# A change to a kernel

A Trainium2 kernel in raw Bass. Each change is traced through the code before it is run; then its result is given, and at the end why.

## The inputs

From the reference program:

~~~python
kernel_name = 'mk_hybrid_d1_jaxref_r8_982b76'
~~~

The reference program's inputs, by name, type and shape:

~~~text
L0_attn_a_x: float32 [4, 512, 128]
L0_attn_a_Wq: float32 [128, 128]
L0_attn_a_bq: float32 [128]
L0_attn_a_Wk: float32 [128, 128]
L0_attn_a_bk: float32 [128]
L0_attn_a_Wv: float32 [128, 128]
L0_attn_a_bv: float32 [128]
L0_attn_a_Wo: float32 [128, 128]
L0_attn_a_bo: float32 [128]
L0_attn_b_norm_g: float32 [128]
L0_attn_b_norm_b: float32 [128]
L0_attn_b_Wconcept: float32 [128, 128]
L0_attn_b_bconcept: float32 [128]
L0_attn_b_Wcg: float32 [128, 128]
L0_attn_b_bcg: float32 [128]
L0_attn_b_Wfg: float32 [64, 128]
L0_attn_b_bfg: float32 [64]
L0_attn_b_Wtg: float32 [1, 128]
L0_attn_b_btg: float32 [1]
L0_attn_b_Wband: float32 [4, 128]
L0_attn_b_bband: float32 [4]
L0_attn_b_Wsp: float32 [128, 128]
L0_attn_b_freq_importance: float32 [64]
L0_attn_b_log_decay: float32 [64]
L0_attn_b_frequencies: float32 [64]
L0_attn_b_dt: float32 [64]
L0_attn_b_Wgate: float32 [128, 128]
L0_attn_b_bgate: float32 [128]
L0_attn_b_Wfs: float32 [128, 128]
L0_attn_b_output_scale: float32 [1]
L0_attn_b_norm2_g: float32 [128]
L0_attn_b_norm2_b: float32 [128]
L0_attn_b_W1: float32 [512, 128]
L0_attn_b_b1: float32 [512]
L0_attn_b_W2: float32 [128, 512]
L0_attn_b_b2: float32 [128]
L0_ffn_W1: float32 [8, 512, 128]
L0_ffn_W2: float32 [8, 128, 512]
L0_ffn_Wr: float32 [8, 128]
~~~

## The kernel

This version passes the check below. Parts that the changes do not touch are left out, as marked.

~~~python
import math
from contextlib import ExitStack
import concourse.bass as bass
import numpy as np
from concourse import mybir
ALU = mybir.AluOpType
ACT = mybir.ActivationFunctionType
AX = mybir.AxisListType
F32 = mybir.dt.float32
BF16 = mybir.dt.bfloat16
I32 = mybir.dt.int32
U32 = mybir.dt.uint32
P = 128
B, S, D = 4, 512, 128
NT = B * S // P
# ... lines 16 to 18 left out
NE, DFF = 8, 512
FT = DFF // P
NSLOT = (2 * NT * P + NE * (P - 1)) // P
GT = TPB
NG = NT // GT
def full_tiles(groups):
    return max(0, -(-(2 * groups * GT * P - NE * (P - 1)) // P))
STAGE_GROUPS = (NG - 2, NG - 1, NG)
FIRST = (0, full_tiles(NG - 2), full_tiles(NG - 1), NSLOT)
STAGES = len(STAGE_GROUPS)
REGION = B * S + P
MW_PIECES = 4
ROW = D + 1
# ... lines 32 to 45 left out
    def __init__(self, engine, semaphore, base=0):
        self.engine, self.semaphore, self.count, self.base = engine, semaphore, 0, base
# ... lines 48 to 61 left out
    def sem(name):
        made.append(nc.alloc_semaphore(f"{tag}_{name}"))
        return made[-1]
    ctx.callback(clear)
    return sem
def bc(ap, n, at):
    shape = list(ap.shape)
    return ap.unsqueeze(at).to_broadcast(shape[:at] + [n] + shape[at:])
# ... lines 70 to 74 left out
def over_slot_tiles(engine, step, steps=NSLOT + 3, begin=0):
    for i in range(begin, UNROLLED):
        step(i, i % 4)
    with engine.Fori(UNROLLED, LOOPED, 4) as i:
        for u in range(4):
            step(i + u, u)
    for i in range(LOOPED, steps):
        step(i, i % 4)
class Router:
    def __init__(self, nc, ctx, c, mw, pads, xs_dram, s_weights):
        def sb(name, shape, dt=F32):
            return ctx.enter_context(nc.sbuf_tensor(f"r_{name}", shape, dt))
# ... lines 87 to 91 left out
        self.rows = sb("rows", [P, 2, NT, ROW])
# ... lines 93 to 100 left out
        self.before = sb("before", [P, NT + 1, NE], BF16)
        self.pos = sb("pos", [P, NT, NE])
        self.mine = sb("mine", [P, NT, 2, NE])
        self.slot = sb("slot", [P, NT, 2])
# ... lines 105 to 121 left out
    def begin(self, sem, x, bank_t, bank_r, bank_n):
# ... lines 123 to 134 left out
        self.s_lg, self.s_lgc = sem("logits"), sem("logits_copied")
        self.s_ch = sem("chosen")
        self.s_rank = sem("ranks")
        self.s_total = sem("totals")
        self.s_gap = sem("gap")
        self.s_egap = sem("exp_gap")
        self.s_gate = sem("expert_gates")
        self.s_slot = sem("slots")
# ... lines 143 to 149 stand in the diff
        self.chain.did(dve.memset(self.taken[:, :], 0.0))
        self.chain.did(dve.memset(self.reached[:, 0:1], 0.0))
        self.chain.link(dve.memset(self.before[:, 0, :], 0.0))
    def moments(self, dve, g, tiles=range(GT)):
# ... lines 154 to 161 left out
    def rescale(self, dve, g, tiles=range(GT)):
        dve.wait_ge(self.s_rstd, g + 1)
        for t in tiles:
            n = g * GT + t
            dve.tensor_scalar(self.rows[:, 0, n, 0:D], self.x[:, n, :], self.mv[:, n, 0:1], self.rstd[:, n:n + 1],
                              ALU.subtract, ALU.mult).then_inc(self.s_xn, 1)
    def normalize(self, dve, g):
        self.rescale(dve, g)
    def highest(self, dve, g, src, k):
        ch, ts = self.chain, slice(g * GT, (g + 1) * GT)
        work, top = self.work[:, ts, :], self.top[:, k, ts]
        ch.link(dve.tensor_reduce(top, src[:, ts, :], AX.X, ALU.max))
        ch.link(dve.tensor_tensor(work, src[:, ts, :], bc(top, NE, 2), ALU.is_equal))
        ch.link(dve.tensor_tensor(work, work, bc(self.c["falling"][:, :], GT, 1), ALU.mult))
    def first_of(self, dve, g, k):
        ch, ts = self.chain, slice(g * GT, (g + 1) * GT)
        work, first = self.work[:, ts, :], self.first[:, ts]
        ch.link(dve.tensor_reduce(first, work, AX.X, ALU.max))
        ch.link(dve.tensor_tensor(self.oh[:, k, ts, :], work, bc(first, NE, 2), ALU.is_equal))
    def choice(self, dve, g, part):
        ch, ts = self.chain, slice(g * GT, (g + 1) * GT)
        if part == 0:
# ... lines 184 to 187 left out
        elif part == 1:
# ... lines 189 to 191 left out
        elif part == 2:
# ... lines 193 to 205 left out
    def first_choice(self, dve, g):
        self.choice(dve, g, 0)
        self.choice(dve, g, 1)
    def second_choice(self, dve, g):
        self.choice(dve, g, 2)
        self.choice(dve, g, 3)
# ... lines 212 to 215 left out
    def slots(self, dve, g):
        ch, ts = self.chain, slice(g * GT, (g + 1) * GT)
        dve.wait_ge(self.s_rank, g + 1)
        ch.link(dve.tensor_tensor(self.pos[:, ts, :], self.rank_sums(g).rearrange("p (t e) -> p t e", e=NE),
                                  bc(self.c["region"][:, :], GT, 1), ALU.add))
        for k in range(2):
            ch.did(dve.tensor_tensor(self.mine[:, ts, k, :], self.oh[:, k, ts, :], self.pos[:, ts, :], ALU.mult))
        ch.settle()
        ch.link(dve.tensor_reduce(self.slot[:, ts, :], self.mine[:, ts, :, :], AX.X, ALU.add))
        dve.tensor_copy(self.sloti[:, ts, :], self.slot[:, ts, :]).then_inc(self.s_slot, 1)
    def plan(self, dve, s):
# ... lines 227 to 266 left out
    def inverse_root(self, pool, g):
        ts = slice(g * GT, (g + 1) * GT)
        pool.wait_ge(self.s_mv, (g + 1) * GT)
        pool.tensor_scalar(self.std[:, ts], self.mv[:, ts, 1], EPS, None, ALU.add).then_inc(self.s_var, 1)
        pool.wait_ge(self.s_var, g + 1)
        pool.tensor_tensor(self.rstd[:, ts], self.std[:, ts], self.c["minus_half"][:, 0, :], ALU.pow).then_inc(self.s_rstd, 1)
    def copies(self, act, g):
        self.copy_T(act, g)
        self.copy_rows(act, g)
    def copy_T(self, act, g):
        act.wait_ge(self.s_t, g + 1)
        if g:
            act.wait_ge(self.s_lg, g)
        act.activation(self.xnT[:, :], self.bank_t(g), ACT.Copy).then_inc(self.s_tc, 1)
    def copy_logits(self, act, g):
        act.wait_ge(self.s_lg, g + 1)
        act.activation(self.lg[:, g * GT:(g + 1) * GT, :].rearrange("p t e -> p (t e)"), self.logit_sums(g),
                       ACT.Copy).then_inc(self.s_lgc, 1)
    def copy_rows(self, act, g):
        act.wait_ge(self.s_xn, (g + 1) * GT)
        act.activation(self.rows[:, 1, g * GT:(g + 1) * GT, 0:D], self.rows[:, 0, g * GT:(g + 1) * GT, 0:D],
# ... lines 288 to 291 left out
    def transposes(self, pe, g):
        pe.wait_ge(self.s_xn, GT * g + GT)
        if g:
            pe.wait_ge(self.s_tc, g)
        for t in range(GT):
            mm = pe.transpose(self.bank_t(g)[:, t * P:(t + 1) * P], self.rows[:, 0, GT * g + t, 0:D],
                              self.c["ident"][:, :])
        mm.then_inc(self.s_t, 1)
    def logits(self, pe, g):
        pe.wait_ge(self.s_weights, 16)
        pe.wait_ge(self.s_tc, g + 1)
        if g:
            pe.wait_ge(self.s_slot, g)
        for t in range(GT):
            mm = pe.matmul(self.logit_sums(g)[:, t * NE:(t + 1) * NE], self.xnT[:, t * P:(t + 1) * P],
                           self.mw["wr"][:, :], start=True, stop=True)
        mm.then_inc(self.s_lg, 1)
    def ranks(self, pe, g):
        flat = lambda a: a.rearrange("p a b -> p (a b)")
        pe.wait_ge(self.s_ch, g + 1)
        pe.matmul(self.rank_sums(g), self.c["before_bf"][:, :], flat(self.chosen[:, g * GT:(g + 1) * GT, :]),
                  start=True, stop=False)
        pe.matmul(self.rank_sums(g), self.c["ones_bf"][:, :], flat(self.before[:, g * GT:(g + 1) * GT, :]),
                  start=False, stop=True).then_inc(self.s_rank, 1)
    def totals(self, pe, s):
        pe.wait_ge(self.s_slot, STAGE_GROUPS[s])
        if s:
            pe.wait_ge(self.s_off, 2 * s)
        pe.matmul(self.total_sums(s), self.c["ones_bf"][:, :], self.before[:, STAGE_GROUPS[s] * GT, :], start=True,
# ... lines 321 to 327 left out
        sp.dma_start(self.xs_dram[NE * REGION:NE * REGION + NE * P, :],
                     self.pad_rows[NE * P:2 * NE * P, :]).then_inc(self.s_pad, 16)
# ... lines 330 to 336 stand in the diff
                         self.c["row_number"][:, :]).then_inc(self.s_number, 1)
        pool.wait_ge(self.s_number, 1)
    def scatter(self, pool, g, k, tiles=range(GT)):
        pool.wait_ge(self.s_slot, g + 1)
        if k:
            pool.wait_ge(self.s_copy, g + 1)
        else:
            pool.wait_ge(self.s_xn, (g + 1) * GT)
# ... lines 345 to 351 stand in the diff
    def __init__(self, ps, x, c, mw, router, xs_dram, ys_dram, s_weights):
        self.ps, self.x, self.c, self.mw, self.router = ps, x, c, mw, router
        self.xs_dram, self.ys_dram, self.s_weights = xs_dram, ys_dram, s_weights
    def begin(self, sem, buffers, staged):
# ... lines 356 to 370 left out
        self.s_res = [[sem(f"results_loaded{k}_{g}") for g in range(NG)] for k in range(2)]
# ... lines 372 to 383 left out
    def vector(self, dve, i, u):
        j = i
        if active(j):
            if isinstance(j, int) and j == 0:
                dve.wait_ge(self.s_weights, 16 * 2 * MW_PIECES)
            self.planned(dve, j)
            w = dve.value_load(self.router.eoff[0:1, bass.ds(j, 1)], min_val=0, max_val=(NE - 1) * DFF)
            if later(j, 2):
                dve.wait_ge(self.s_m1, j - 1)
            dve.tensor_copy(self.w1[:, u % 2, :], self.mw["w1"][:, bass.ds(w, DFF)]).then_inc(self.s_w1, 1)
        j = i - 1
        if active(j):
            q = (u - 1) % 4
            if later(j, 4):
                dve.wait_ge(self.s_y, (j - 3) * 2)
            dve.wait_ge(self.s_x, j + 1)
            dve.tensor_copy(self.target[:, q:q + 1], self.xg[:, q, D:ROW]).then_inc(self.s_tgt, 1)
        j = i - 3
        if active(j):
            q = (u - 3) % 4
            if later(j, 4):
                dve.wait_ge(self.s_st[q], (j - q) * 4)
            dve.wait_ge(self.s_tgt, j + 1)
            dve.tensor_copy(self.targeti[:, q:q + 1], self.target[:, q:q + 1]).then_inc(self.s_y, 1)
            dve.wait_ge(self.s_m2, j + 1)
            dve.tensor_copy(self.y[:, q, :], self.psY(u + 1)).then_inc(self.s_y, 1)
# ... lines 410 to 422 left out
    def tensor(self, pe, i, u):
        j = i
        if active(j):
            if isinstance(j, int) and j == 0:
                pe.wait_ge(self.s_weights, 16 * 2 * MW_PIECES)
            pe.wait_ge(self.s_xg[u], (j - u) * 4 + 16)
            if later(j, 1):
                pe.wait_ge(self.s_xc, j)
            pe.transpose(self.psX(), self.xg[:, u, 0:D], self.c["ident"][:, :]).then_inc(self.s_x, 1)
        j = i - 1
        if active(j):
            pe.wait_ge(self.s_xc, j + 1)
            pe.wait_ge(self.s_w1, j + 1)
            if later(j, 2):
                pe.wait_ge(self.s_h, j - 1)
            for f in range(FT):
                mm = pe.matmul(self.psH(u + 1)[:, f * P:(f + 1) * P], self.w1[:, (u + 1) % 2, f * P:(f + 1) * P],
                               self.xgT[:, (u + 1) % 2, :], start=True, stop=True)
            mm.then_inc(self.s_m1, 1)
        j = i - 2
        if active(j):
            self.planned(pe, j)
            w = pe.value_load(self.router.eoff[0:1, bass.ds(j, 1)], min_val=0, max_val=(NE - 1) * DFF)
            pe.wait_ge(self.s_h, j + 1)
            if later(j, 2):
                pe.wait_ge(self.s_y, (j - 1) * 2)
            for f in range(FT):
                mm = pe.matmul(self.psY(u), self.hT[:, u % 2, f * P:(f + 1) * P],
                               self.mw["w2"][:, bass.ds(w + f * P, P)], start=(f == 0), stop=(f == FT - 1))
            mm.then_inc(self.s_m2, 1)
# ... lines 453 to 489 left out
    def store(self, sp, out):
# ... lines 491 to 493 left out
        sp.wait_ge(self.s_stored, 16 * NG)
def last_experts(nc, experts, out):
    with ExitStack() as ctx:
        sem = phase_semaphores(nc, ctx, "moe1")
        experts.begin(sem, {k: ctx.enter_context(nc.sbuf_tensor(f"moe1_{k}", shape, dt))
# ... lines 499 to 522 left out
NH, DH = 16, 8
HG = 4
UNITS = B * NH // HG
GROUPS = NH // HG
MROW = 9 * DH
KROWS = MROW + 2
SLOTS = 7
# ... lines 530 to 532 left out
def attention(nc, ps, x, x_rows, c, consts, att, parts_dram, router, turns, experts, store, load_moe_weights, load_ssm_weights):
    with ExitStack() as ctx:
        def sb(name, shape, dt=F32):
            return ctx.enter_context(nc.sbuf_tensor(f"at_{name}", shape, dt))
        sem = phase_semaphores(nc, ctx, "at")
        w = {k: sb(f"w_{k}", list(v.shape)) for k, v in att.items()}
        hats = sb("hats", [P, 2, SLOTS, HG, S], BF16)
        hatq, hatk = hats[:, 0, :, :, :], hats[:, 1, :, :, :]
# ... lines 541 to 545 left out
        mT = sb("mT", [2 * HG, S], BF16)
        oT_more = sb("oT_more", [P, S])
        oT = lambda u: oT_more if u % 5 == 4 else w["rotary"][:, u % 5, :]
        rden = sb("rden", [P, NH])
# ... lines 550 to 563 left out
        part = carve(6 * S).bitcast(BF16).rearrange("p (a k i t) -> p a k i t", a=2, k=2, i=3)
# ... lines 565 to 570 left out
        s_mv, s_std, s_xn, s_t, s_xc = sem("moments"), sem("std"), sem("xn"), sem("xnT_psum"), sem("xnT_copied")
        s_pr, s_rot, s_v = sem("projected"), sem("rotated"), sem("values")
        s_full, s_p0, s_r1, s_p1, s_p2 = (sem(f"split{k}") for k in range(5))
        s_store = [sem(f"parts_stored{b}") for b in range(B)]
        s_hat = [sem(f"hat{i}") for i in range(SLOTS)]
# ... lines 576 to 584 left out
        router_bank = lambda g: bankM if g < NG - 2 else ps[:, 1, :]
        router.begin(sem, x, router_bank, router_bank, lambda s: router_bank(STAGE_GROUPS[s] - 1))
        turns.begin(sem)
        turns.later(sem)
        idle = Carver(router.rows[:, :, :, :].rearrange("p k t o -> p (k t o)"))
        angle_temp = idle.take(4 * (TPB + 1) * NF)
        bias_temp = [idle.take(TOK)[0:3, :] for k in range(2)]
        early, late_q, late_k = Carver(vall[:, :, :].rearrange("p t d -> p (t d)")), \
            Carver(hatq[:, FREED, :, :].bitcast(F32).rearrange("p s h t -> p (s h t)")), \
            Carver(hatk[:, FREED, :, :].bitcast(F32).rearrange("p s h t -> p (s h t)"))
        home = {"w1": late_q, "hT": late_q, "ytok": late_k}
        experts.begin(sem, {k: home.get(k, early).make(shape, dt) for k, (shape, dt) in Experts.SHAPES.items()}, staged=True)
# ... lines 597 to 600 left out
        NA, NB_ = len(A_CHUNKS), 10
# ... lines 602 to 604 left out
        def tail_rounds_before(u):
            b, r = u // GROUPS, 0
            if b == 0:
                return 0
# ... lines 609 to 629 stand in the diff
                pe.wait_ge(s_xn, TPB * (b + 1))
                if b >= 2:
# ... lines 632 to 646 left out
                                   w["wv"][:, :], start=True, stop=True)
                mm.then_inc(s_pr, 1)
# ... lines 649 to 655 stand in the diff
                    pe.matmul(bankA(n)[:, col:col + (t + 1) * P], hatq[0:MROW, slot, h, t * P:(t + 1) * P],
                              hatk[0:MROW, slot, h, 0:(t + 1) * P], start=True, stop=True)
# ... lines 658 to 660 left out
            def b_chunk(u, k):
                n, slot = NB_ * u + k, u % SLOTS
# ... lines 663 to 666 left out
                for h, t, bank, col in B_CHUNKS[k // 2]:
                    if bank == k % 2:
                        mm = pe.matmul(bankB(n)[:, col:col + WIDTH[t]], hatk[0:KROWS, slot, h, t * P:(t + 1) * P],
                                       hatq[0:KROWS, slot, h, t * P:S], start=True, stop=True)
                mm.then_inc(s_b, 1)
            def pv(u, t):
                b, g = u // GROUPS, u % GROUPS
# ... lines 674 to 680 left out
                for h in range(HG):
                    chunk, col = PLACE[h, t]
                    mm = pe.matmul(bankO[32 * h:32 * h + 32, t * P:S], vext[:, t, HG * g + h, :],
# ... lines 684 to 687 left out
            def max_rows(u):
                pe.wait_ge(s_mh, 2 * (u + 1))
                if u:
                    bank_m_read(("rows", u - 1))
                out = bankM.bitcast(BF16)
                for t in range(TPB):
                    mm = pe.transpose(out[0:2 * HG, t * P:(t + 1) * P],
                                      mh[:, t, :, :].rearrange("p i h -> p (i h)"), c["ident_bf"][:, :])
                mm.then_inc(s_mt, 1)
            def bank_m_read(use):
                what, n = use
                pe.wait_ge(*{"rows": (s_mc, n + 1), "tail": (s_tc, n + 1), "transposes": (router.s_tc, n + 1),
                             "logits": (router.s_lgc, n + 1), "ranks": (router.s_slot, n + 1)}[what])
            def tail(b, r):
                last, dst = b == B - 1, tail_bank(b, r)
                if r == 0:
                    pe.wait_ge(s_oc, GROUPS * (b + 1))
# ... lines 705 to 710 left out
                for t in range(TPB):
                    to = dst[:, t * P:(t + 1) * P]
                    if r < 4:
                        mm = pe.transpose(to, oT(GROUPS * b + t)[:, r * P:(r + 1) * P], c["ident"][:, :])
# ... lines 715 to 719 left out
            def route(what, group):
                {"transposes": router.transposes, "logits": router.logits, "ranks": router.ranks,
                 "totals": router.totals}[what](pe, group)
            def unread(bank, n):
                for _ in range(n):
                    pe.matmul(ps[:, bank, :].rearrange("p (k n) -> p k n", n=P), c["ident"][:, :], bc(c["ident"][:, :], TPB, 1),
# ... lines 726 to 740 left out
            for u in range(2):
                for k in range(NA):
# ... lines 743 to 748 left out
                    elif (u, k) > (0, 2):
                        pe.matmul(ps[:, 5, :].rearrange("p (k n) -> p k n", n=P), c["ident_bf"][:, :],
                                  bc(c["ident_bf"][:, :], TPB, 1), start=True, stop=True)
# ... lines 752 to 756 left out
            used = ("rows", 0)
            for u in range(UNITS):
                for j in range(NA):
# ... lines 760 to 766 left out
                    if j == 4 and u + 1 < UNITS:
                        bank_m_read(used)
                        max_rows(u + 1)
                        used = ("rows", u + 1)
                    if j % 2 and (u, k) in TAIL:
                        bank_m_read(used)
                        b, r = TAIL[u, k]
# ... lines 774 to 813 stand in the diff
            def moments(b):
                dve.wait_ge(s_x[b], 16)
# ... lines 816 to 820 left out
            def normalize(b):
                ts = slice(b * TPB, (b + 1) * TPB)
                dve.wait_ge(s_std, b + 1)
                ch.link(dve.reciprocal(rstd[:, ts], std[:, ts]))
                if b >= 2:
                    dve.wait_ge(s_t, b - 1)
                for t in range(TPB):
                    n = b * TPB + t
                    dve.tensor_scalar(xn[:, b % 2, t, :], x[:, n, :], mv[:, n, 0:1], rstd[:, n:n + 1],
                                      ALU.subtract, ALU.mult).then_inc(s_xn, 1)
# ... lines 831 to 837 left out
            def values(b):
                dve.wait_ge(s_pr, 5 * b + 5)
                dve.tensor_tensor(vall[:, b * TPB:(b + 1) * TPB, :],
                                  ps[:, 6 + b % 2, :].rearrange("p (t d) -> p t d", d=D),
                                  bc(w["bv"][:, :], TPB, 1), ALU.add).then_inc(s_v, 1)
            def rests(b):
                for k in range(2):
                    dve.wait_ge(s_full, 2 * b + k + 1)
                    dve.wait_ge(s_p0, 2 * b + k + 1)
                    if b:
                        dve.wait_ge(s_p2, 2 * (b - 1) + k + 1)
                    dve.tensor_tensor(rest[:, k, :], full[:, b % 2, k, :], part[:, b % 2, k, 0, :],
# ... lines 850 to 878 left out
            def tail(b, r):
                bank = tail_bank(b, r)
                dve.wait_ge(s_tt, 6 * b + r + 1)
                if r < 4:
# ... lines 883 to 887 left out
                    dve.reciprocal(rden[:, :], o[:, :, DH]).then_inc(s_rd, 1)
                    dve.wait_ge(s_rd, 4 * b + r + 1)
                    dve.tensor_tensor(on[:, r, :].rearrange("p (h d) -> p h d", d=DH), o[:, :, 0:DH],
                                      bc(rden[:, :], DH, 2), ALU.mult).then_inc(s_tc, 1)
# ... lines 892 to 895 left out
                    xb = x[:, b * TPB:(b + 1) * TPB, :]
                    dve.tensor_tensor(xb, bank.rearrange("p (t d) -> p t d", d=D), xb, ALU.add).then_inc(s_tc, 1)
# ... lines 898 to 904 stand in the diff
            moments(1)
            normalize(1)
# ... lines 907 to 909 left out
            moments(2)
            rests(0)
            normalize(2)
            rotate(1)
            values(1)
            moments(3)
            rests(1)
            normalize(3)
# ... lines 918 to 929 left out
            for u in range(UNITS):
                for j in range(NA):
# ... lines 932 to 936 left out
                    if j % 2 and at in ROUTE_DVE:
# ... lines 938 to 965 stand in the diff
            router.first_choice(dve, 3)
# ... lines 967 to 977 stand in the diff
        @block.scalar
        def _(act):
            for k in WQKV:
                act.dma_start(w[k][tuple([slice(None)] * len(w[k].shape))], att[k]).then_inc(s_wqkv, 16)
# ... lines 982 to 986 left out
            def copy_xnT(b):
                act.wait_ge(s_t, b + 1)
                if b >= 2:
                    act.wait_ge(s_pr, 5 * (b - 1))
# ... lines 991 to 997 stand in the diff
            def second_parts(b):
                for k in range(2):
# ... lines 1000 to 1009 stand in the diff
                    act.wait_ge(s_md, 16 * u)
                act.activation(mT[:, :], bankM.bitcast(BF16)[0:2 * HG, 0:S], ACT.Copy).then_inc(s_mc, 1)
            def place_values(b):
                if b:
                    act.wait_ge(s_pv, GROUPS * b)
# ... lines 1015 to 1017 left out
                src = vall[:, b * TPB:(b + 1) * TPB, :].rearrange("p t (h d) -> p (t h) d", d=DH)
                act.activation(vext[:, :, :, 0:DH].rearrange("p t h d -> p (t h) d"), src, ACT.Copy).then_inc(s_vx, 1)
# ... lines 1020 to 1025 left out
            def o_copy(u):
                b, g = u // GROUPS, u % GROUPS
                act.wait_ge(s_pv, u + 1)
                if u >= 5:
                    act.wait_ge(s_tt, 6 * ((u - 5) // GROUPS) + 4)
# ... lines 1031 to 1048 left out
                store(b)
            turns.dt_gate(act)
# ... lines 1051 to 1057 stand in the diff
                    act.wait_ge(s_b, n + 1)
                    if j == 0 and u >= 2:
# ... lines 1060 to 1065 left out
                    if j % 2 and at in ROUTE_ACT:
                        what, group = ROUTE_ACT[at]
                        {"copy_T": router.copy_T, "copy_rows": router.copy_rows, "copy_logits": router.copy_logits}[what](act, group)
                if u:
                    o_copy(u - 1)
                    if u % GROUPS == 0:
# ... lines 1072 to 1087 stand in the diff
            expert(7)
            expert(8)
            over_slot_tiles(act, lambda i, u: experts.scalar(act, i, u), begin=9)
# ... lines 1091 to 1093 left out
            experts.scale_first(act)
        @block.gpsimd
        def _(pool):
            def sums(b):
                for k in range(2):
                    pool.wait_ge(s_rot, 4 * b + 2 * k + 2)
                    if b >= 2:
                        pool.wait_ge(s_p0, 2 * (b - 2) + k + 1)
                        pool.wait_ge(s_r1, 2 * (b - 2) + k + 1)
# ... lines 1103 to 1109 stand in the diff
                    pool.tensor_tensor(part[:, b % 2, k, 2, :], rest[:, k, :], part[:, b % 2, k, 1, :],
                                       ALU.subtract).then_inc(s_p2, 1)
# ... lines 1112 to 1115 left out
            pool.memset(vext[:, :, :, DH:DH + 1], 1.0).then_inc(s_fill, 1)
# ... lines 1117 to 1121 left out
            for b in range(B):
                xb = x[:, b * TPB:(b + 1) * TPB, :]
                pool.tensor_tensor(xb, xb, bc(w["bo"][:, :], TPB, 1), ALU.add).then_inc(s_bo, 1)
            pool.wait_ge(s_const, 16 * (len(consts) - 1))
            pool.wait_ge(s_half, 1)
            def add_attention(b):
                xb = x[:, b * TPB:(b + 1) * TPB, :]
# ... lines 1129 to 1135 stand in the diff
                    router.rescale(pool, u // GROUPS - 1)
                for t in range(TPB):
                    pool.wait_ge(s_e, NB_ * u + (8 if t < 2 else 10))
                    chunk, col = PLACE[0, t]
                    if t == 2:
                        own = pt[:, u % 2, chunk, :].rearrange("p (h q) -> p h q", h=HG)[:, :, 0:P]
                    else:
                        own = pt[:, u % 2, 0:HG, col:col + P]
                    pool.affine_select(out=own, in_=own, compare_op=ALU.is_ge, fill=0.0, base=0,
                                       pattern=[[0, HG], [1, P]], channel_multiplier=-1).then_inc(s_causal, 1)
                if u < turns.PARTS:
                    turns.angles(pool, u, angle_temp, bias_temp)
# ... lines 1148 to 1170 stand in the diff
            router.scatter(pool, 3, 0, range(2, 4))
            expert(13)
            router.scatter(pool, 3, 1, range(0, 2))
            expert(14)
            router.scatter(pool, 3, 1, range(2, 4))
            over_slot_tiles(pool, lambda i, u: experts.results(pool, i, u), NSLOT + 4, begin=15)
            experts.add_first(pool)
        @block.sync
        def _(sp):
            def load_x(b):
                ts = slice(b * TPB, (b + 1) * TPB)
# ... lines 1182 to 1194 stand in the diff
            load_x(0)
            sp.dma_start(c["ident"][:, :], consts["ident"]).then_inc(s_ident, 16)
# ... lines 1197 to 1205 left out
            sp.wait_ge(s_one, 1)
            sp.dma_start(hatk[MROW:KROWS, :, :, :].rearrange("p s h t -> p (s h) t"),
# ... lines 1208 to 1214 stand in the diff
                if u + 1 < UNITS:
# ... lines 1216 to 1222 stand in the diff
                    load_moe_weights(sp, u - 6)
                if u == 2:
                    router.spare_tiles(sp)
            def load(i, u):
                if active(i):
                    experts.load(sp, i, u)
# ... lines 1229 to 1241 left out
            over_slot_tiles(sp, load, begin=FIRST[2])
            experts.load_results(sp)
# ... lines 1244 to 1255 left out
class Moments:
# ... lines 1257 to 1263 left out
    def moments(self, dve, src, g):
# ... lines 1265 to 1269 left out
    def inverse_root(self, pool, minus_half, g):
        ts = slice(g * TPB, (g + 1) * TPB)
        pool.wait_ge(self.s_mv, (g + 1) * TPB)
        pool.tensor_scalar(self.std[:, ts], self.mv[:, ts, 1], EPS, None, ALU.add).then_inc(self.s_std, 1)
        pool.wait_ge(self.s_std, g + 1)
        pool.tensor_tensor(self.rstd[:, ts], self.std[:, ts], minus_half, ALU.pow).then_inc(self.s_rstd, 1)
    def normalize(self, dve, dst, src, g):
        dve.wait_ge(self.s_rstd, g + 1)
        for t in range(g * TPB, (g + 1) * TPB):
            dve.tensor_scalar(dst[:, t, :], src[:, t, :], self.mv[:, t, 0:1], self.rstd[:, t:t + 1],
                              ALU.subtract, ALU.mult).then_inc(self.s_done, 1)
class Turns:
    EARLY = ("dt_row", "freq_row", "steps", "bias_rows", "fi_row", "fi_col", "log_decay")
    def __init__(self, nc, ctx, c, dram):
        def sb(name, shape, dt=F32):
            return ctx.enter_context(nc.sbuf_tensor(f"tu_{name}", shape, dt))
# ... lines 1286 to 1294 left out
    def begin(self, sem):
# ... lines 1296 to 1304 left out
    def angles(self, pool, part, temp, rows3):
# ... lines 1306 to 1313 left out
        def halves(a, hi, lo):
# ... lines 1315 to 1383 left out
def ssm(nc, ps, x, c, w, weights_loaded, tables_loaded, router, turns):
    with ExitStack() as ctx:
        def sb(name, shape, dt=F32):
            return ctx.enter_context(nc.sbuf_tensor(f"sm_{name}", shape, dt))
        sem = phase_semaphores(nc, ctx, "sm")
# ... lines 1389 to 1414 left out
        part = cut(5120, 512)
# ... lines 1416 to 1426 left out
        s_mv, s_std, s_rstd, s_xh = sem("moments"), sem("std"), sem("rstd"), sem("xh")
# ... lines 1428 to 1450 left out
        router.begin(sem, x, lambda g: ps[:, 0, :], lambda g: ps[:, 1, :], lambda s: ps[:, 2, :])
# ... lines 1452 to 1456 left out
        def _(dve):
            ch = Chain(dve, s_ch)
            def moments(b):
# ... lines 1460 to 1464 left out
            def normalize(b):
                dve.wait_ge(s_rstd, b + 1)
                if b >= 2:
                    dve.wait_ge(s_t, b - 1)
                for t in range(TPB):
                    n = b * TPB + t
                    dve.tensor_scalar(xh[:, b % 2, t, :], x[:, n, :], mv[:, n, 0:1], rstd[:, 1, n:n + 1],
                                      ALU.subtract, ALU.mult).then_inc(s_xh, 1)
# ... lines 1473 to 1476 left out
            def turn_back(b):
# ... lines 1478 to 1482 left out
                for k, m in enumerate((m1, m2)):
                    dve.tensor_tensor(m, u, bc(fgcs[:, b % 2, k, :, :], 2, 2), ALU.mult).then_inc(s_m, 1)
# ... lines 1485 to 1653 left out
        def _(pool):
# ... lines 1655 to 1680 left out
            def bias_x(b):
                pool.wait_ge(s_xh, TPB * (b + 1))
                xb = x[:, tiles(b), :]
                pool.tensor_tensor(xb, xb, bc(w["b2"][:, :], TPB, 1), ALU.add).then_inc(s_xb, 1)
# ... lines 1685 to 1975 left out
def constants():
    f = np.float32
    k = np.arange(P)
    rows = lambda a: np.ascontiguousarray(np.broadcast_to(np.asarray(a, f).reshape(1, -1), (P, np.size(a))))
# ... lines 1980 to 1988 left out
def pad_rows():
    rows = np.zeros((2 * NE * P, ROW), np.float32)
# ... lines 1991 to 2041 left out
def ssm_weights(inputs):
# ... lines 2043 to 2045 left out
    rows = lambda a: np.ascontiguousarray(np.broadcast_to(a.reshape(1, -1), (P, a.size)))
# ... lines 2047 to 2073 left out
def attention_weights(inputs):
    g = lambda name: np.asarray(inputs[f"L0_attn_a_{name}"])
    rows = lambda a: np.ascontiguousarray(np.broadcast_to(a[None, :], (P, P)))
# ... lines 2077 to 2095 left out
def whole(nc, x_dram, out_dram, pads, consts, att, ssm_w, moe_w):
    whole_of = lambda t: t[tuple([slice(None)] * len(t.shape))]
    with ExitStack() as ctx:
        ps = ctx.enter_context(nc.psum_tensor("ps", [P, 8, S], F32))
        x = ctx.enter_context(nc.sbuf_tensor("x", [P, NT, D], F32))
        mw = {k: ctx.enter_context(nc.sbuf_tensor(f"moe_{k}", list(v.shape), F32)) for k, v in moe_w.items()}
        c = place_constants(nc, ctx, consts)
        s_wr = ctx.enter_context(nc.semaphore("router_weights_loaded"))
        s_mw = ctx.enter_context(nc.semaphore("moe_weights_loaded"))
        s_sw = ctx.enter_context(nc.semaphore("ssm_weights_loaded"))
        s_tab = ctx.enter_context(nc.semaphore("ssm_tables_loaded"))
        xs = nc.dram_tensor("expert_rows", [NE * (REGION + P), ROW], F32, kind="Internal").ap()
        ys = nc.dram_tensor("expert_results", [2 * (NT + NE) * P, D], F32, kind="Internal").ap()
        parts = nc.dram_tensor("parts", [B, 2, 3, P, S], BF16, kind="Internal").ap()
        router = Router(nc, ctx, c, mw, pads, xs, s_wr)
# ... lines 2111 to 2124 left out
        experts = Experts(ps, x, c, mw, router, xs, ys, s_mw)
# ... lines 2126 to 2157 left out
~~~

## The check

Each version is built for the chip and then run in the instruction-level simulator with its race detector on. The run must end, and the outputs must be finite and agree with the reference within bounds. A version can fail by a data race, a semaphore race, a deadlock, NaN or inf, wrong values, a read of memory that it has not written, or a refusal by the build. The simulator fills memory that was never written with NaN and refuses most reads of bytes that still belong to an earlier tile.

## Change 1, to the kernel above

~~~diff
--- before.py
+++ after.py
@@ -143,7 +143,7 @@
         self.s_off = sem("expert_offsets")
         self.s_pads = sem("pad_offsets")
         self.s_pad = sem("pad_rows_written")
-        self.s_scat = sem("scattered")
+        self.s_scat = [sem(f"rows_of_stage{s}_scattered") for s in range(STAGES)]
         self.chain = None
     def start(self, dve):
         self.chain = Chain(dve, self.s_chain)
@@ -330,7 +330,8 @@
     def rows_written(self, sp, s, pads=NE):
         if s == STAGES - 1:
             sp.wait_ge(self.s_pad, 16 * pads)
-        sp.wait_ge(self.s_scat, 16 * 2 * GT * STAGE_GROUPS[s])
+        for k in range(s + 1):
+            sp.wait_ge(self.s_scat[k], 16 * 2 * GT * (STAGE_GROUPS[k] - (STAGE_GROUPS[k - 1] if k else 0)))
         sp.wait_ge(self.s_off, 2 * (s + 1))
     def numbers(self, pool):
         pool.tensor_copy(self.rows[:, :, :, D:ROW].rearrange("p k t o -> p (k t o)"),
@@ -345,7 +346,7 @@
         for t in tiles:
             n = g * GT + t
             pool.indirect_dma_start(self.xs_dram[:, :], bass.IndirectOffsetOnAxis(self.sloti[:, n, k:k + 1], 0),
-                                    self.rows[:, k, n, :], None).then_inc(self.s_scat, 16)
+                                    self.rows[:, k, n, :], None).then_inc(self.s_scat[max(0, g - 1)], 16)
 class Experts:
     SHAPES = {"xg": ([P, 4, ROW], F32), "xgT": ([P, 2, P], F32), "w1": ([P, 2, DFF], F32), "hT": ([P, 2, DFF], F32),
               "y": ([P, 4, D], F32), "target": ([P, 4], F32), "targeti": ([P, 4], U32), "ytok": ([P, 2, NT, D], F32)}
@@ -609,21 +610,22 @@
             return 6 * (b - 1) + sum((v, k) < (u, 2) for v, k in TAIL_AT[b - 1])
         TAIL_AT = [[(5, 0), (5, 1), (5, 3), (5, 4), (6, 0), (6, 1)],
                    [(9, 0), (9, 1), (9, 3), (9, 4), (10, 0), (10, 1)],
-                   [(13, 3), (13, 4), (14, 0), (14, 1), (14, 3), (14, 4)]]
+                   [(13, 0), (13, 1), (13, 3), (13, 4), (14, 0), (14, 1)]]
         TAIL = {at: (b, r) for b, rounds in enumerate(TAIL_AT) for r, at in enumerate(rounds)}
         halves = (range(0, 2), range(2, 4))
         ROUTE_PE = {(8, 0): ("transposes", 0), (8, 3): ("logits", 0), (11, 3): ("ranks", 0),
-                    (12, 3): ("transposes", 1), (13, 0): ("logits", 1), (15, 1): ("ranks", 1), (15, 3): ("totals", 0)}
+                    (12, 0): ("transposes", 1), (12, 3): ("logits", 1), (14, 3): ("ranks", 1), (15, 0): ("totals", 0),
+                    (15, 2): ("transposes", 2), (15, 4): ("logits", 2)}
         ROUTE_ACT = {(8, 1): ("copy_T", 0), (8, 2): ("copy_rows", 0), (8, 4): ("copy_logits", 0),
-                     (12, 4): ("copy_T", 1), (13, 0): ("copy_rows", 1), (13, 1): ("copy_logits", 1)}
+                     (12, 1): ("copy_T", 1), (12, 2): ("copy_rows", 1), (12, 4): ("copy_logits", 1), (15, 3): ("copy_T", 2)}
         ROUTE_DVE = {(6, 4): ("moments", 0, halves[0]), (7, 0): ("moments", 0, halves[1]),
-                     (10, 2): ("choice", 0, 0), (10, 3): ("choice", 0, 1), (11, 1): ("choice", 0, 2),
-                     (11, 2): ("choice", 0, 3), (12, 0): ("slots", 0),
+                     (9, 2): ("choice", 0, 0), (10, 2): ("choice", 0, 1), (10, 3): ("choice", 0, 2),
+                     (11, 1): ("choice", 0, 3), (11, 4): ("slots", 0),
                      (10, 4): ("moments", 1, halves[0]), (11, 0): ("moments", 1, halves[1]),
-                     (13, 2): ("choice", 1, 0), (14, 2): ("choice", 1, 1), (14, 4): ("choice", 1, 2),
-                     (15, 0): ("choice", 1, 3), (15, 2): ("slots", 1),
-                     (15, 3): ("moments", 2, halves[0]), (15, 4): ("moments", 2, halves[1])}
-        SCATTERS = {12: (0, 0), 13: (0, 1)}
+                     (13, 2): ("choice", 1, 0), (14, 0): ("choice", 1, 1), (14, 1): ("choice", 1, 2),
+                     (14, 2): ("choice", 1, 3), (14, 3): ("moments", 2, range(GT)), (14, 4): ("slots", 1),
+                     (15, 0): ("plan", 0), (15, 1): ("rescale", 2)}
+        SCATTERS = {12: (0, 0), 13: (0, 1), 14: (1, 0), 15: (1, 1)}
         @block.tensor
         def _(pe):
             def transposed(b):
@@ -649,7 +651,7 @@
             def a_chunk(u, k):
                 n, slot = NA * u + k, u % SLOTS
                 if k == 0:
-                    pe.wait_ge(s_hat[slot], 96 * (u // SLOTS + 1))
+                    pe.wait_ge(s_hat[slot], 32 * (u // SLOTS + 1))
                 if n >= 3:
                     pe.wait_ge(s_ar, n - 2)
                 for h, t, col in A_CHUNKS[k]:
@@ -774,40 +776,38 @@
                         tail(b, r)
                         used = ("tail", 6 * b + r)
                     if j % 2 and (u, k) in ROUTE_PE:
-                        bank_m_read(used)
-                        used = ROUTE_PE[u, k]
-                        route(*used)
+                        what, group = ROUTE_PE[u, k]
+                        if group < NG - 2 and what != "totals":
+                            bank_m_read(used)
+                            used = (what, group)
+                        route(what, group)
             def expert(i):
                 experts.tensor(pe, i, i % 4)
             for t in range(TPB):
                 pv(UNITS - 1, t)
             tail(B - 1, 0)
             tail(B - 1, 1)
-            router.transposes(pe, 2)
+            router.ranks(pe, 2)
             tail(B - 1, 2)
             tail(B - 1, 3)
             expert(0)
-            router.logits(pe, 2)
             tail(B - 1, 4)
             expert(1)
             tail(B - 1, 5)
-            expert(2)
-            expert(3)
-            router.ranks(pe, 2)
-            expert(4)
             router.totals(pe, 1)
-            expert(5)
+            for i in range(2, 6):
+                expert(i)
             pe.wait_ge(router.s_off, 4)
             router.transposes(pe, 3)
             expert(6)
             router.logits(pe, 3)
-            expert(7)
-            expert(8)
-            expert(9)
+            for i in range(7, 10):
+                expert(i)
             router.ranks(pe, 3)
             expert(10)
+            expert(11)
             router.totals(pe, 2)
-            over_slot_tiles(pe, lambda i, u: experts.tensor(pe, i, u), begin=11)
+            over_slot_tiles(pe, lambda i, u: experts.tensor(pe, i, u), begin=12)
         @block.vector
         def _(dve):
             ch = Chain(dve, s_chain)
@@ -898,7 +898,8 @@
             def route(what, group, *which):
                 if what == "moments":
                     dve.wait_ge(s_add, group + 1)
-                {"moments": router.moments, "choice": router.choice, "slots": router.slots}[what](dve, group, *which)
+                {"moments": router.moments, "rescale": router.rescale, "choice": router.choice, "slots": router.slots,
+                 "plan": router.plan}[what](dve, group, *which)
             dve.memset(c["eps"][:, :], EPS).then_inc(s_eps, 1)
             moments(0)
             normalize(0)
@@ -938,28 +939,26 @@
                         route(*ROUTE_DVE[at])
                 if u + 2 < UNITS:
                     negate(u + 2)
-            router.plan(dve, 0)
             def expert(i):
                 experts.vector(dve, i, i % 4)
-            router.normalize(dve, 2)
+            router.first_choice(dve, 2)
+            router.second_choice(dve, 2)
             tail(B - 1, 0)
             tail(B - 1, 1)
+            router.slots(dve, 2)
             tail(B - 1, 2)
             tail(B - 1, 3)
             expert(0)
-            router.first_choice(dve, 2)
             tail(B - 1, 4)
             expert(1)
-            router.second_choice(dve, 2)
             tail(B - 1, 5)
-            expert(2)
             dve.wait_ge(s_tc, 6 * B)
             router.moments(dve, 3)
+            expert(2)
+            router.plan(dve, 1)
             expert(3)
-            router.slots(dve, 2)
             expert(4)
             router.normalize(dve, 3)
-            router.plan(dve, 1)
             expert(5)
             expert(6)
             router.read_logits(dve, 3)
@@ -967,11 +966,12 @@
             expert(7)
             router.second_choice(dve, 3)
             expert(8)
+            expert(9)
             router.slots(dve, 3)
-            expert(9)
+            expert(10)
+            expert(11)
             router.plan(dve, 2)
-            expert(10)
-            over_slot_tiles(dve, lambda i, u: experts.vector(dve, i, u), begin=11)
+            over_slot_tiles(dve, lambda i, u: experts.vector(dve, i, u), begin=12)
             router.gates(dve)
             turns.vector_setup(dve)
             experts.add_second(dve)
@@ -991,7 +991,7 @@
                 act.activation(xnT[:, b % 2, :], ps[:, b % 2, :], ACT.Copy).then_inc(s_xc, 1)
             def first_parts(b):
                 if b >= 2:
-                    act.wait_ge(s_store[b - 2], 32)
+                    act.wait_ge(s_store[b - 2], 64)
                 for k in range(2):
                     act.wait_ge(s_full, 2 * b + k + 1)
                     act.activation(part[:, b % 2, k, 0, :], full[:, b % 2, k, :], ACT.Copy).then_inc(s_p0, 1)
@@ -1000,10 +1000,12 @@
                     act.wait_ge(s_r1, 2 * b + k + 1)
                     act.activation(part[:, b % 2, k, 1, :], rest[:, k, :], ACT.Copy).then_inc(s_p1, 1)
             def store(b):
-                for k in range(2):
-                    act.wait_ge(s_p2, 2 * b + k + 1)
-                    act.dma_start(parts_dram[b, k].rearrange("i p t -> p i t"),
-                                  part[:, b % 2, k, :, :]).then_inc(s_store[b], 16)
+                by_d = parts_dram[b, 0].rearrange("i p t -> (i p) t").rearrange("(d i h) t -> i d h t", i=3, h=NH)
+                for i in range(3):
+                    act.wait_ge((s_p0, s_p1, s_p2)[i], 2 * b + 1)
+                    act.dma_start(by_d[i], part[:, b % 2, 0, i, :]).then_inc(s_store[b], 16)
+                act.wait_ge(s_p2, 2 * b + 2)
+                act.dma_start(parts_dram[b, 1].rearrange("i p t -> p i t"), part[:, b % 2, 1, :, :]).then_inc(s_store[b], 16)
             def rows_copy(u):
                 act.wait_ge(s_mt, u + 1)
                 if u:
@@ -1051,7 +1053,7 @@
             rows_copy(0)
             place_values(0)
             for b in (2, 3):
-                act.wait_ge(s_store[b], 32)
+                act.wait_ge(s_store[b], 64)
             for u in range(UNITS):
                 for j in range(NB_):
                     n, at = NB_ * u + j, (u, j // 2)
@@ -1072,16 +1074,11 @@
                         place_values(u // GROUPS)
             def expert(i):
                 experts.scalar(act, i, i % 4)
+            router.copy_logits(act, 2)
             o_copy(UNITS - 1)
-            router.copy_T(act, 2)
-            expert(0)
-            router.copy_logits(act, 2)
-            expert(1)
             router.copy_rows(act, 2)
-            expert(2)
-            expert(3)
-            expert(4)
-            expert(5)
+            for i in range(6):
+                expert(i)
             router.copy_T(act, 3)
             expert(6)
             router.copy_rows(act, 3)
@@ -1103,7 +1100,7 @@
                     pool.tensor_tensor(full[:, b % 2, k, :], rot[:, k, 0, :], rot[:, k, 1, :], ALU.add).then_inc(s_full, 1)
             def third_parts(b):
                 if b >= 2:
-                    pool.wait_ge(s_store[b - 2], 32)
+                    pool.wait_ge(s_store[b - 2], 64)
                 for k in range(2):
                     pool.wait_ge(s_p1, 2 * b + k + 1)
                     pool.wait_ge(s_r1, 2 * b + k + 1)
@@ -1129,7 +1126,7 @@
                 pool.wait_ge(s_tc, 6 * (b + 1))
                 pool.tensor_tensor(xb, xb, on[:, :, :], ALU.add).then_inc(s_add, 1)
             for u in range(UNITS):
-                if u in (6, 10, 15):
+                if u in (6, 10, 14):
                     add_attention(u // GROUPS - 1)
                 if u in (7, 11):
                     router.inverse_root(pool, u // GROUPS - 1)
@@ -1148,23 +1145,18 @@
                 if u == turns.PARTS:
                     pool.wait_ge(turns.s_made, 1)
                     router.numbers(pool)
+                if u == 14:
+                    router.inverse_root(pool, 2)
                 if u in SCATTERS:
                     router.scatter(pool, *SCATTERS[u])
-            router.scatter(pool, 1, 0)
-            router.inverse_root(pool, 2)
-            router.scatter(pool, 1, 1)
             def expert(i):
                 experts.results(pool, i, i % 4)
+            router.scatter(pool, 2, 0)
             expert(4)
-            router.scatter(pool, 2, 0, range(0, 2))
             expert(5)
-            router.scatter(pool, 2, 0, range(2, 4))
+            router.scatter(pool, 2, 1)
             router.inverse_root(pool, 3)
-            expert(6)
-            router.scatter(pool, 2, 1, range(0, 2))
-            expert(7)
-            router.scatter(pool, 2, 1, range(2, 4))
-            for i in range(8, 12):
+            for i in range(6, 12):
                 expert(i)
             router.scatter(pool, 3, 0, range(0, 2))
             expert(12)
@@ -1182,13 +1174,11 @@
                 sp.dma_start(x[:, ts, :], x_rows[:, ts, :]).then_inc(s_x[b], 16)
             def load_hats(u):
                 b, g, slot = u // GROUPS, u % GROUPS, u % SLOTS
-                of = lambda k, p: parts_dram[b, k, p].rearrange("(d h) t -> d h t", h=NH)[:, HG * g:HG * (g + 1), :]
-                for i in range(3):
-                    rows = slice(3 * i * DH, 3 * (i + 1) * DH)
-                    sp.dma_start(hatq[rows, slot, :, :], bc(of(0, i), 3, 0)).then_inc(s_hat[slot], 16)
-                    sp.dma_start(hatk[rows, slot, :, :],
-                                 parts_dram[b, 1].rearrange("i (d h) t -> i d h t", h=NH)[:, :, HG * g:HG * (g + 1), :]
-                                 ).then_inc(s_hat[slot], 16)
+                heads = slice(HG * g, HG * (g + 1))
+                q = parts_dram[b, 0].rearrange("i p t -> (i p) t").rearrange("(n h) t -> n h t", h=NH)[:, heads, :]
+                k = parts_dram[b, 1].rearrange("i p t -> (i p) t").rearrange("(n h) t -> n h t", h=NH)[:, heads, :]
+                sp.dma_start(hatq[0:MROW, slot, :, :], bc(q, 3, 0)).then_inc(s_hat[slot], 16)
+                sp.dma_start(hatk[0:MROW, slot, :, :], bc(k, 3, 1)).then_inc(s_hat[slot], 16)
             def max_row(u):
                 sp.wait_ge(s_mc, u + 1)
                 sp.dma_start(hatq[MROW:KROWS, u % SLOTS, :, :], mT[:, :]).then_inc(s_md, 16)
@@ -1208,7 +1198,7 @@
                          bc(c["one_rows"][:, :], SLOTS * HG, 1)).then_inc(s_ones, 16)
             for u in range(SLOTS):
                 if u % GROUPS == 0:
-                    sp.wait_ge(s_store[u // GROUPS], 32)
+                    sp.wait_ge(s_store[u // GROUPS], 64)
                 load_hats(u)
             max_row(0)
             for u in range(UNITS):
@@ -1216,7 +1206,7 @@
                     max_row(u + 1)
                 if u and u + SLOTS - 1 < UNITS:
                     n = u + SLOTS - 1
-                    sp.wait_ge(s_store[n // GROUPS], 32)
+                    sp.wait_ge(s_store[n // GROUPS], 64)
                     sp.wait_ge(s_b, NB_ * u)
                     load_hats(n)
                 if 0 <= u - 6 < 2 * MW_PIECES:
~~~

### Trace

1. Hunks in order.
- `s_scat` becomes three semaphores. `rows_written` waits on each, and `scatter` increments index `max(0, g - 1)`.
- `TAIL_AT[2]`, `ROUTE_PE/ACT/DVE` and `SCATTERS` move groups 1 and 2 earlier.
- The `a_chunk` wait on `s_hat` goes from 96 to 32 per fill.
- The PE loop applies `bank_m_read` only for groups below 2 and not for totals. The PE ending is reordered and its begin becomes 12.
- DVE gains the routes `rescale` and `plan`, and its ending is reordered.
- The `s_store` waits go from 32 to 64. `store` issues four DMAs and writes q in (d i h) row order.
- ACT drops `copy_T(2)` from its ending. Pool moves `add_attention(2)`, `inverse_root(2)` and the scatters.
- `load_hats` uses two DMAs of 72 rows each.

2. Scatter counts. NT=16 and GT=4, so NG=4 and STAGE_GROUPS=(2,3,4). Indices for g=0..3 are 0,0,1,2. One group has 2·4 scatters, or 128. Stage 0 waits for 16·8·2=256, stage 1 for 128 and stage 2 for 128. Each equals the full total of its semaphore, so a later group's DMA completions cannot fill an earlier stage's wait. That matters because the Trainium skill (DMA page) says that when two DMAs in flight share one semaphore, a wait for an intermediate count can pass before the earlier DMA has fully landed. `REGION` indexing is unchanged.

3. Is the q/k pairing still right after the repack? Partition p of `part` is d·16+h.
- q store: `"(d i h) t -> i d h t"` puts part i, depth d at block n=3d+i.
- q load: `bc(q, 3, 0)` gives hatq row r=24c+3d+i.
- k store keeps block n=8j+d. `bc(k, 3, 1)` gives hatk row r=3(8j+d)+c=24j+3d+c.
- Row 0: q part 0 d0, k part 0 d0. Row 1: q part 1 d0, k part 0 d0. Row 29=24+3+2: q part 2 d1, k part 1 d1. Row 71: q part 2 d7, k part 2 d7.

The depths match in every row, and (i,j) covers all nine pairs. Each destination holds 72·4·512 elements and each source 3·24·4·512, so they are equal. Repeated source elements are allowed; the destination names each once.

4. Store and load counts. `store(b)` issues 3+1 DMAs, hence 64. The q part waits are `(s_p0, s_p1, s_p2)[i]` at 2b+1, the k=0 increment of each. The second-half DMA waits `s_p2` at 2b+2, and `s_p2` for k=1 follows `s_p1` and `s_p0` for k=1 through `third_parts` and `rests`. The reuse waits, `act.wait_ge(s_store[b - 2], 64)` and the Pool one, cover all readers. `s_hat` receives two DMAs, so 32, and for unit 7 (slot 0) 64. The refill of slot (u-1)%7 waits `s_b >= NB_ * u`, so unit u-1 is finished. Counts agree.

5. BankM sequence on PE.
- (11,3) ranks 0, then (12,0) waits `s_slot >= 1`, supplied by DVE (11,4).
- Transposes 1 at (12,0). Before `max_rows(13)` the wait is router `s_tc >= 2`, from ACT (12,1).
- (12,3) waits `s_mc >= 14`, then logits 1. (13,0) waits `s_lgc >= 2`, from ACT (12,4).
- Tails at (13,0) to (14,1) interleave with `max_rows(14)` and `max_rows(15)`.
- (14,3) waits `s_mc >= 16`, then ranks 1.
- (15,0) totals skips the bank read, yet `pe.wait_ge(self.s_slot, STAGE_GROUPS[s])` is `s_slot >= 2`, exactly the ranks-1 read.

After that no loop use looks up `used`, since `u + 1 < UNITS` fails at 15.

6. Could the earlier tail deadlock? Tail(2,0) at (13,0) waits `s_oc >= 12`, from `o_copy(11)` at the end of ACT unit 12. That unit needs only unit-12 b chunks, which PE issues before (13,0). `add_attention(2)` at Pool u=14 waits `s_tc >= 18`, from the tail ending at (14,1). Those rounds need causal masks through unit 13, already issued by Pool. `o_copy(13)` needs `s_tt >= 16`, met by (13,4). No cycle.

7. Group 2 chain. DVE (14,3) moments waits `s_add >= 3`. Pool then masks unit 14 and runs `inverse_root(2)`, which waits `s_mv >= 12`. Scatter (1,0) waits `s_slot >= 2`, from DVE (14,4), which needs PE ranks at (14,3). DVE (15,0) plan needs PE totals (15,0). DVE (15,1) rescale waits `s_rstd >= 3`, incremented before that scatter. PE (15,2) waits `s_xn >= 12`, ACT (15,3) waits `s_t >= 3`, and PE (15,4) waits `s_tc >= 3`. ACT's job at (15,3) needs no later PE work than that slot's b chunk. The chain moves forward only.

8. Bank 1 at unit 15. Transposes 2 write `ps[:, 1, :]` while b chunks and PV of the last units run. Is bank 1 one of the banks of `bankB` or `bankO`? Those definitions and `tail_bank` are left out. The name `router_bank`, with bank 1 reserved for late groups, fits an A bank, whose chunks are finished well before unit 15. Every DVE read of A chunks precedes the rescale that raises `s_xn`. Whether hidden filler matmuls through `unread` touch bank 1 cannot be seen. This stays residual risk.

9. PE/DVE endings. ACT `copy_logits(2)` follows (15,4), and the DVE choices follow it. PE `ranks(2)` waits `s_ch >= 3`, and `slots(2)` waits `s_rank >= 3` after DVE tail 1, which PE issues before the ranks. `totals(1)` waits `s_slot >= 3` and `s_off >= 2`, both earlier. DVE `plan(1)` after expert 2 feeds `pe.wait_ge(router.s_off, 4)`. Bank 1 is therefore read before transposes 3.

10. Does normalize(3) hang? It waits Pool `inverse_root(3)`, behind experts 4 and 5 and scatter (2,1). Against DVE, `expert(4)` before `normalize` and Pool's `expert(5)` before the root keep their old relation. Scatter (2,1) needs `s_copy >= 3`, and ACT's `copy_rows(2)` now precedes all experts. PE steps 2 to 5 need w1 tiles up to 4 and y of tile 1 (`s_y >= 4`), both by DVE step 4.

11. Later steps. DVE step 9 needs PE step 8, while slots(3) needs PE ranks(3) after step 9. PE step 9 needs w1 tile 8 and `s_y >= 12`, from DVE step 8. DVE step 11 needs PE step 10; PE step 11 needs w1 tile 10, from DVE step 10. DVE tile 8 waits `s_st[0] >= 32`, the stores of tiles 0 and 4 by Pool, which come before scatter 3. Stage starts are 0, 9 and 17, so tiles up to 16 need only plan 1. The begins agree: PE and DVE each cover 0 to 11 and then 12; ACT covers 0 to 8 and then 9; Pool covers 4 to 14 and then 15.

12. Earlier loading of tile 0 into `vall`. Its last reader is `place_values(3)` at the end of ACT unit 12. `rows_written(0)` waits `s_off >= 2`, which follows totals 0 and PE's `s_mc >= 16` wait, produced by ACT later than that. Ordered. Group 2 scatters may overlap stage 0 loads, but tiles below `full_tiles(NG - 2)`=9 are full for those groups, so the rows differ.

13. Weighing. No printed line yields a wrong count, a cycle or a misplaced row. The riskiest new access is the group 2 transpose into bank 1 inside unit 15. It is closed on the printed side by `pe.wait_ge(self.s_xn, GT * g + GT)` behind DVE's A reads, while the bank map is hidden. The forecast is a pass, with a hidden bank conflict as the main alternative.

Verdict before the run: it passes the check (chance of passing: 77 in 100).

### Result

The version passed the check. It also gave the right result on a Trainium2 chip.

## Why change 1 passed

A near version failed with a semaphore race:

~~~text
SemaphoreRace: Pool (I-6491) increments semaphore 181:at_scattered from 256 to 272 and is not ordered after SP (I-6854)'s wait for it >= 256, which can be met by Pool (I-6405) (incremented it to 16), Pool (I-6408) (incremented it to 32), Pool (I-6411) (incremented it to 48), Pool (I-6414) (incremented it to 64), Pool (I-6427) (incremented it to 80), Pool (I-6430) (incremented it to 96), Pool (I-6433) (incremented it to 112), Pool (I-6436) (incremented it to 128), Pool (I-6455) (incremented it to 144), Pool (I-6458) (incremented it to 160), Pool (I-6461) (incremented it to 176), Pool (I-6464) (incremented it to 192), Pool (I-6477) (incremented it to 208), Pool (I-6480) (incremented it to 224) [cut]
~~~

From that version to this one:

~~~diff
--- before.py
+++ after.py
@@ -144,5 +144,5 @@
         self.s_pads = sem("pad_offsets")
         self.s_pad = sem("pad_rows_written")
-        self.s_scat = sem("scattered")
+        self.s_scat = [sem(f"rows_of_stage{s}_scattered") for s in range(STAGES)]
         self.chain = None
     def start(self, dve):
@@ -331,5 +331,6 @@
         if s == STAGES - 1:
             sp.wait_ge(self.s_pad, 16 * pads)
-        sp.wait_ge(self.s_scat, 16 * 2 * GT * STAGE_GROUPS[s])
+        for k in range(s + 1):
+            sp.wait_ge(self.s_scat[k], 16 * 2 * GT * (STAGE_GROUPS[k] - (STAGE_GROUPS[k - 1] if k else 0)))
         sp.wait_ge(self.s_off, 2 * (s + 1))
     def numbers(self, pool):
@@ -346,5 +347,5 @@
             n = g * GT + t
             pool.indirect_dma_start(self.xs_dram[:, :], bass.IndirectOffsetOnAxis(self.sloti[:, n, k:k + 1], 0),
-                                    self.rows[:, k, n, :], None).then_inc(self.s_scat, 16)
+                                    self.rows[:, k, n, :], None).then_inc(self.s_scat[max(0, g - 1)], 16)
 class Experts:
     SHAPES = {"xg": ([P, 4, ROW], F32), "xgT": ([P, 2, P], F32), "w1": ([P, 2, DFF], F32), "hT": ([P, 2, DFF], F32),
~~~

The riskiest place is the scatter count. `router.slots(dve, 2)` now stands before `expert(0)` on DVE, and on Pool `router.scatter(pool, 2, 0)` now stands before `expert(4)`, so that scatter no longer follows the expert steps.

In the passing kernel, `slots(dve, 2)` came after `expert(3)`. Those steps wait on `s_x`, which PE raises only after `s_xg`. By the printed names, SP's `experts.load` fills that after `rows_written` for stage 0 (its lines are left out). That put every group 2 increment behind SP's wait.

The near version kept one `s_scat`. Groups 0 and 1 make 16 scatters, which is 256. The message names Pool (I-6491), raising `at_scattered` from 256 to 272, as not ordered after SP (I-6854)'s wait for 256. That increment is the 17th, likely the first of group 2. The rule for DMA increments like these: one that a wait did not count must be ordered after that wait or after the increments that the wait counted.

`self.s_scat[max(0, g - 1)]` sends groups 0 and 1 to one semaphore, group 2 to the second and group 3 to the third. The loop in `rows_written` waits for 256, 128 and 128, the full total of each, so no increment remains uncounted. The Trainium skill's DMA page gives the chip side: completions of a later DMA in flight can fill a shared count before the earlier data has landed.

The trace in hindsight. The forecast was right. Step 2 decided it: the totals 256, 128 and 128 recount correctly. It did not say that moving `slots(2)` ahead of `expert(0)` on DVE, together with moving `scatter(2, 0)` ahead of `expert(4)` on Pool, is what makes the single `s_scat` unsafe; step 12 only noted the overlap of group 2 scatters with stage 0 loads.

Step 6 is false in "needs only unit-12 b chunks". ACT unit 12 also runs `copy_T`, `copy_rows` and `copy_logits` of group 1, waiting for `s_t` 2, `s_xn` 8 and `s_lg` 2, and `o_copy(11)` waits for `s_pv` 12. The PE transposes and logits stand at (12, 0) and (12, 3), before (13, 0), so the conclusion stands.

Step 8 rested on left-out bank definitions. The pass shows no bank 1 conflict in this version.

To carry over. When a change moves a producer's DMA issues ahead of work that used to follow a consumer's wait, check whether later increments of the same semaphore are still ordered after that wait or after the increments that it counts. If they are not, restore that order or give each stage its own semaphore, waited on at its full total.
